# A change to a kernel

A Trainium2 kernel in raw Bass. Each change is traced through the code before it is run; then its result is given, and at the end why.

## The inputs

From the reference program:

~~~python
kernel_name = 'mk_gnn_resnorm_d1_gnn_r8_6ab0a4'
_drawn_inputs = setup_inputs
def setup_inputs(seed: int=0):
    np.random.seed(seed)
    _w = jnp.asarray
    def _rec_inputs():
        import jax
        import jax.numpy as jnp
        _gk = jax.random.key(seed)
        x = -0.0005121 + 1.001 * jax.random.normal(jax.random.fold_in(_gk, 1), (6250, 64), jnp.float32)
        src = jax.random.randint(jax.random.fold_in(_gk, 2), (200000,), 0, 6250, jnp.int32)
        dst = jax.random.randint(jax.random.fold_in(_gk, 3), (200000,), 0, 6250, jnp.int32)
        _o = jnp.argsort(dst, stable=True)
        src = src[_o]
        dst = dst[_o]
        return (x, src, dst)
    x, src, dst = _rec_inputs()
    def _L0_gnn_setup():
        import jax, jax.numpy as jnp
        import numpy as np
        N_NODES = 6250
        N_EDGES = 100000
        IN_CH = 64
        HID = 128
        OUT_CH = 64
        BN_EPS = 1e-05
        key = jax.random.key(seed)
        k = jax.random.split(key, 6)
        x = jax.random.normal(k[0], (N_NODES, IN_CH), dtype=jnp.float32)
        edge_index = jax.random.randint(k[1], (2, N_EDGES), 0, N_NODES, dtype=jnp.int64)
        gamma = jnp.ones((IN_CH,), dtype=jnp.float32)
        beta = jnp.zeros((IN_CH,), dtype=jnp.float32)
        W1 = jax.random.normal(k[2], (2 * IN_CH, HID), dtype=jnp.float32) * 0.05
        b1 = jnp.zeros((HID,), dtype=jnp.float32)
        W2 = jax.random.normal(k[3], (HID, OUT_CH), dtype=jnp.float32) * 0.05
        b2 = jnp.zeros((OUT_CH,), dtype=jnp.float32)
        return {'x': x, 'edge_index': edge_index, 'gamma': gamma, 'beta': beta, 'W1': W1, 'b1': b1, 'W2': W2, 'b2': b2}
    _L0_gnn_all = _L0_gnn_setup()
    _L0_gnn_in = {k: v for k, v in _L0_gnn_all.items() if k in ('gamma', 'beta', 'W1', 'b1', 'W2', 'b2')}
    del _L0_gnn_all
    return {'x': x, 'src': src, 'dst': dst, 'L0_gnn_gamma': _L0_gnn_in['gamma'], 'L0_gnn_beta': _L0_gnn_in['beta'], 'L0_gnn_W1': _L0_gnn_in['W1'], 'L0_gnn_b1': _L0_gnn_in['b1'], 'L0_gnn_W2': _L0_gnn_in['W2'], 'L0_gnn_b2': _L0_gnn_in['b2']}
def setup_inputs(seed=0):
    import zlib
    import numpy as np
    out = dict(_drawn_inputs(seed))
    spreads = {'L0_gnn_gamma': (1.0, 0.2),
     'L0_gnn_beta': (0.0, 0.504),
     'L0_gnn_b1': (0.0, 0.1),
     'L0_gnn_b2': (0.0, 0.1)}
    factors = {}
    for name, (base, spread) in spreads.items():
        noise = np.random.default_rng([zlib.crc32(name.encode()), seed]).standard_normal(out[name].shape)
        drawn = base * np.exp(spread * noise) if base else spread * noise
        out[name] = jnp.asarray(drawn.astype(out[name].dtype))
    for name, factor in factors.items():
        out[name] = (out[name] * factor).astype(out[name].dtype)
    return out
~~~

## The kernel

This version passes the check below. Parts that the changes do not touch are left out, as marked.

~~~python
import concourse.bass as bass
import concourse.mybir as mybir
import numpy as np
from contextlib import ExitStack
def edge_conv_program(nc, x, src, dst, gamma, beta, W1, b1, W2, b2, out):
    f32, i32, bf16 = mybir.dt.float32, mybir.dt.int32, mybir.dt.bfloat16
    ALU, ACT, AX = mybir.AluOpType, mybir.ActivationFunctionType, mybir.AxisListType
    P = 128
    N, C = x.shape
    E = src.shape[0]
    HID = W1.shape[1]
    C1 = C + 1
    TG = 4
    GE = TG * P
    WI = 2
    WE = WI * GE
    SL = 42
    NPC = 3
    SR = SL * NPC
    WB = 7
    NI = -(-E // (2 * WE)) * WI
    NW = -(-(NI // WI) // WB) * WB
    NI = NW * WI
    S = NW * WE
    BASE = (0, E - S)
    TILES = S // P
    SB = 112
    NB = TILES // SB
    PN, TN = P, -(-N // P)
    LR = N - (PN - 1) * TN
    XG = -(-TN // TG)
    TH = -(-TN // 2)
    AG = -(-TH // TG)
    AU = 2 * AG - (TN % 2 if TH % TG == 1 else 0)
    AS = 4
    NOH = 14
    AHEAD = 5
    PICKED = 28
    REST = 8
    NX = 12
    NXB = 8
    NS = 4
    LB = NW - WB
    GROUPS = [(w, w + WB) for w in range(0, LB, WB)] + [(LB, NW - 2), (NW - 2, NW - 1), (NW - 1, NW)]
    ROWS = 64 + SL
    SCALE = -(2.0 ** 112)
    EPS = 1e-5
    FAR = 1.0e6
    GT = -(-E // P)
    ND = 6
    assert C == 64 and HID == P and S <= E < 2 * S and TILES == NB * SB and 0 < LR < TN and PN * TN <= N + SL and TN == 2 * TH - 1 and NW <= P
    assert E - S >= 1 and 2 * S - E >= GE and SB % TG == 0
    total = PICKED * TN
    picked, fill, tiles = [], [], 0
    for k in range(NI):
        if tiles == (len(picked) + 1) * TN:
            picked.append(k + 1)
        want = total * max(k - 1, 0) // (NI - REST) - tiles
        fill.append(max(0, min(want, 9, (len(picked) + 1) * TN - tiles, total - tiles)))
        tiles += fill[k]
    ahead = [min(total, max(sum(fill[0:k + 1]) + AHEAD if k else 0, min(k, 2) * NOH // 2)) for k in range(NI + 1)]
    gathered = [k for k in range(NI) if k not in picked]
    ends = {w1 * WI + 2: (n, w0 % WB, w0 % WB + w1 - w0) for n, (w0, w1) in enumerate(GROUPS)}
    LAST = NI - 3
    first_step = [0] + [k + 1 for k in picked]
    assert len(picked) == PICKED and tiles == total and picked[-1] < LAST and GROUPS[-3][1] * WI + 2 == NI - 2
    assert all(ahead[k] - NOH <= sum(fill[0:k]) for k in range(NI + 1)) and all(fill[k] == 0 for k in range(2))
    def wide_rows(k):
        return k in gathered and gathered.index(k) >= NX
    def wide_slot(i):
        return (i + NX // 2) % NXB
    taken = [k for k in range(NI) if not wide_rows(k)]
    def sides(k):
        return 1 if k == 0 else 2
    def landed(g):
        return 16 * TG * sides(gathered[g])
    def wide_landed(i):
        return 16 * TG * 2 * (i // NXB + 1)
    keys_dram = nc.dram_tensor("keys_dram", [NW, 2 * WE], bf16, kind="Internal").ap()
    reset_dram = nc.dram_tensor("reset_dram", [NW, 2 * WE], bf16, kind="Internal").ap()
    a_dram = nc.dram_tensor("a_dram", [N + SL, NPC, HID], bf16, kind="Internal").ap()
    b_dram = nc.dram_tensor("b_dram", [P * TN, HID], f32, kind="Internal").ap()
    xp_dram = nc.dram_tensor("xp_dram", [N + SL, C], f32, kind="Internal").ap()
    ctx = ExitStack()
    with ctx:
        def sb(name, shape, dt=f32):
            return ctx.enter_context(nc.sbuf_tensor(name, shape, dt))
        def pb(name, shape, dt=f32):
            return ctx.enter_context(nc.psum_tensor(name, shape, dt))
        def sem(name):
            return ctx.enter_context(nc.semaphore(name))
        ident = sb("ident", [P, P])
        ones = sb("ones", [P, P])
        eps_col = sb("eps_col", [P, 1])
        part_col = sb("part_col", [P, 1])
        upper = sb("upper", [P, 1])
        slot0 = sb("slot0", [P, 1])
        slot_row = sb("slot_row", [P, SL])
        slot_rep = sb("slot_rep", [1, SR])
        slot_key = sb("slot_key", [P, 1])
        zeros = sb("zeros", [P, NPC * HID], bf16)
        zeros_f = sb("zeros_f", [P, C])
        src_t = sb("src_t", [P, 2 * NB * P], i32)
        src_ix = sb("src_ix", [P, NB, SB, 2], i32)
        dst_r = sb("dst_r", [NW, 2, WE + 2], i32)
        win_key = sb("win_key", [NW, 2])
        win_pick = sb("win_pick", [NW, 2])
        step_t = sb("step_t", [P, 2, WE + 1])
        order_col = sb("order_col", [NW, 1])
        last_key = sb("last_key", [P, NI, TG, 2])
        first_a = sb("first_a", [1, 2, NW + 1], i32)
        first_o = sb("first_o", [1, 2, NW + 1], i32)
        first_f = sb("first_f", [1, 2, NW + 1])
        span = sb("span", [1, 2, NW])
        order = sb("order", [1, 8])
        in_order = sb("in_order", [1, 1], i32)
        tail_ix = sb("tail_ix", [P, WB], i32)
        tail_f = sb("tail_f", [P, WB])
        tail_far = sb("tail_far", [P, WB])
        xtab = sb("xtab", [P, TN, NPC, C], bf16)
        late = sb("late", [P, 2 * TH * C])
        part = sb("part", [P, C])
        part_sq = sb("part_sq", [P, C])
        w_a = sb("w_a", [P, HID])
        w_b = sb("w_b", [P, HID])
        w_ab = sb("w_ab", [P, HID])
        w_xs = sb("w_xs", [P, HID])
        w2 = sb("w2", [HID, C])
        b1c = sb("b1c", [HID, 1])
        bias1 = sb("bias1", [HID, 1])
        b2b = sb("b2b", [P, C])
        gam = sb("gam", [P, 1])
        bet = sb("bet", [P, 1])
        bn = sb("bn", [P, 6])
        oh = sb("oh", [P, NOH, 2 * GE], bf16)
        node0 = sb("node0", [P, 1])
        minus_key = sb("minus_key", [P, 1])
        xb = sb("xb", [P, NXB, TG, 2, HID])
        kb = sb("kb", [P, NS, 2 * WE], bf16)
        rb = sb("rb", [P, NS, WE], bf16)
        aw = sb("aw", [SR, NS, 2, HID], bf16)
        hid = sb("hid", [HID, 2, 2, GE])
        runmax = sb("runmax", [P, 2, GE])
        xwin = sb("xwin", [ROWS, WB, C])
        bias2 = sb("bias2", [ROWS, WB, C])
        y = sb("y", [ROWS, WB, C])
        norm = sb("norm", [ROWS, 5, WB])
        best = sb("best", [P, 1 + N])
        pair_ix = sb("pair_ix", [P, 2], i32)
        dst_row = sb("dst_row", [1, P], i32)
        col_row = sb("col_row", [1, P], i32)
        msg = sb("msg", [C1, P])
        acc = sb("acc", [P, C1])
        xblk = sb("xblk", [P, C])
        cen_sq = sb("cen_sq", [P, C])
        nrm = sb("nrm", [P, 5])
        yblk = sb("yblk", [P, C])
        src_tv = src_t[:, :].rearrange("p (h b e) -> p h b e", h=2, b=NB)
        src_b = src_t[0:PN, 0:2 * GE]
        xn = late[:, :].rearrange("p (t c) -> p t c", c=C)
        xn_v = late[:, :].rearrange("p (q a) -> p q a", q=TH)
        xf = late[0:C, 0:2 * P]
        node_key = best[0:PN, 0:GE].bitcast(bf16)
        xg = best[:, GE:3 * GE].rearrange("p (u e) -> p u e", u=2)
        onehot = best[0:SR, 3 * GE:5 * GE].bitcast(bf16).rearrange("p (u h e) -> p u h e", u=2, h=2)
        pick = best[:, 5 * GE:5 * GE + 2 * TG * 2 * SL].rearrange("p (u n s) -> p u n s", u=2, s=SL)
        xp = best[:, 7 * GE:9 * GE].rearrange("p (h e) -> p h e", h=2)
        a_st = oh[:, :, :].rearrange("p n e -> p (n e)")[:, 0:2 * AS * TG * NPC * HID]\
            .rearrange("p (s t h w c) -> p s t h w c", s=AS, t=TG, h=2, w=NPC)
        rows = best[:, 10 * GE:10 * GE + 2 * TG * 2 * C1].rearrange("p (u n c) -> p u n c", u=2, c=C1)
        xs = xb[:, :, :, :, :].rearrange("p u t h c -> p (u t h c)").rearrange("p (u t h c) -> p u t h c", t=TG, h=2, c=C)
        a_slots = oh[:, :, :].rearrange("p n e -> p (n e)").bitcast(f32)[:, 0:AS * TG * NPC * HID]\
            .rearrange("p (s e) -> p s e", s=AS)
        b_st = [xb[:, NX // 2 + g, :, :, :] for g in range(2)] + \
            [a_slots[:, g, 0:TG * 2 * HID].rearrange("p (t h c) -> p t h c", t=TG, h=2) for g in (3, 0, 1, 2)] + [xb[:, NX // 2, :, :, :]]
        pair = xs[:, 0, 0, :, :]
        down = best[0:NW, 7 * GE:7 * GE + WE + 1].bitcast(bf16).rearrange("p (h e) -> p h e", h=2)
        a_rows = a_st[:, :, :, :, :, :].rearrange("p s t h w c -> p s (t h) (w c)")
        keys = hid[0:NW, 0, :, :].rearrange("p h e -> p (h e)").bitcast(bf16).rearrange("p (h e) -> p h e", h=2)
        reset = hid[0:NW, 1, :, :].rearrange("p h e -> p (h e)").bitcast(bf16).rearrange("p (h e) -> p h e", h=2)
        step = step_t[0:NW, :, :]
        sums = step_t[:, :, :].rearrange("p h e -> p (h e)")[0:ROWS, 0:WB * C].rearrange("p (w c) -> p w c", c=C)
        res, cen = part[:, :], part_sq[:, :]
        xt = best[:, 0:TH * PN]
        xt_v = xt.rearrange("p (q e) -> p q e", e=PN)
        fold = best[:, TH * PN:TH * PN + P]
        stat = best[:, TH * PN + P:TH * PN + P + 16]
        squares = kb[:, :, :].rearrange("p s e -> p (s e)").bitcast(f32)[:, 0:TH * PN]
        src_f = rb[:, :, :].rearrange("p s e -> p (s e)").bitcast(f32)[0:SB, 0:2 * NB * P]\
            .rearrange("p (h b e) -> p h b e", h=2, b=NB)
        last_r = best[0:NW, 8 * GE:8 * GE + 2 * WE].rearrange("p (h e) -> p h e", h=2)
        ps_x = pb("ps_x", [P, GE])
        ps_h = pb("ps_h", [HID, 2, GE])
        ps_mr = pb("ps_mr", [P, GE])
        ps_acc = pb("ps_acc", [P, GE])
        ps_g = pb("ps_g", [P, 2, GE])
        ps_k = pb("ps_k", [P, GE])
        acc_v = ps_acc[0:ROWS, 0:WB * C1].rearrange("p (w c) -> p w c", c=C1)
        slots_ps = ps_acc[:, GE - SL:GE]
        slots_v = slots_ps.rearrange("p (a n) -> p a n", a=1).to_broadcast([P, TG * 2, SL])
        ps_xt = [ps_x, ps_k]
        ps_a = [ps_x, ps_mr, ps_k, ps_g[:, 1, :]]
        ps_order = ps_acc[0:1, 0:1]
        node_keys_ps = ps_k[0:PN, :].bitcast(bf16)
        ps_sum = ps_g[:, 0, 0:1]
        ps_var = ps_g[:, 0, 1:2]
        ps_bias = ps_g[:, 0, 2:3]
        ps_slot = ps_mr[0:SR, 0:1]
        ps_tail = ps_mr[0:ROWS, 0:WB + 1]
        last_keys_ps = ps_acc[:, 0:TG * NW]
        ps_src = [ps_h[:, 0, :], ps_h[:, 1, :]]
        X_PARTS = [(0, 3 * TG), (3 * TG, TH)]
        SRC_GROUPS = [(1, 3), (3, 5), (5, NB)]
        LAST_GROUPS = [(i, h) for i in range(WI) for h in range(2)]
        consts_ready, ones_ready, zeros_ready = sem("consts_ready"), sem("ones_ready"), sem("zeros_ready")
        cols_ready = sem("cols_ready")
        x_hi, x_rest, x_mid, x_lo = sem("x_hi"), sem("x_rest"), sem("x_mid"), sem("x_lo")
        src_first, src_in, dst_in = sem("src_first"), sem("src_in"), sem("dst_in")
        x_in = [sem(f"x_in{n}") for n in range(2)]
        fold_sum_ready, warm, x_pads_ready, xt_pads_ready = sem("fold_sum_ready"), sem("warm"), sem("x_pads_ready"), sem("xt_pads_ready")
        win_in, par_in = sem("win_in"), sem("par_in")
        pads_ready = sem("pads_ready")
        src_f_ready, src_ps, src_ix_ready = sem("src_f_ready"), sem("src_ps"), sem("src_ix_ready")
        xt_ps, xt_sb = sem("xt_ps"), sem("xt_sb")
        part_ready, sum_ps, mean_ready, sq_ready, var_ps = sem("part_ready"), sem("sum_ps"), sem("mean_ready"), sem("sq_ready"), sem("var_ps")
        std_in, std_ready, fold_ready, bias_ps, weights_ready = sem("std_in"), sem("std_ready"), sem("fold_ready"), sem("bias_ps"), sem("weights_ready")
        keys_ready, reset_ready, step_ready = sem("keys_ready"), sem("reset_ready"), sem("step_ready")
        last_r_ready, last_ps, last_ready = sem("last_r_ready"), sem("last_ps"), sem("last_ready")
        order_ready, order_ps, flag_ready = sem("order_ready"), sem("order_ps"), sem("flag_ready")
        slot_ps, slot_key_ready = sem("slot_ps"), sem("slot_key_ready")
        firsts_ready, tail_ps, tail_ready = sem("firsts_ready"), sem("tail_ps"), sem("tail_ready")
        a_ps, a_hi, a_rest, a_mid, a_lo = sem("a_ps"), sem("a_hi"), sem("a_rest"), sem("a_mid"), sem("a_lo")
        a_out = [sem(f"a_out{s}") for s in range(AS)]
        b_ps, b_even, b_odd, b_first, b_out = sem("b_ps"), sem("b_even"), sem("b_odd"), sem("b_first"), sem("b_out")
        keys_out, xp_out = sem("keys_out"), sem("xp_out")
        dve_step = sem("dve_step")
        rows_in = [sem(f"rows_in{u}") for u in range(NX)]
        wide_in = [sem(f"wide_in{u}") for u in range(NXB)]
        wide_ps = sem("wide_ps")
        key_in = [sem(f"key_in{s}") for s in range(NS)]
        rst_in = [sem(f"rst_in{s}") for s in range(NS)]
        aw_in = [sem(f"aw_in{s}") for s in range(NS)]
        xwin_in = sem("xwin_in")
        src_b_in, node_key_ready, node_ps = sem("src_b_in"), sem("node_key_ready"), sem("node_ps")
        oh_ready, segment_ps = sem("oh_ready"), sem("segment_ps")
        distance, onehot_ready, pick_ready = sem("distance"), sem("onehot_ready"), sem("pick_ready")
        x_ps, x_sb = sem("x_ps"), sem("x_sb")
        hid_ps, hid_sb = sem("hid_ps"), sem("hid_sb")
        msg_ps, turn_ps, run_ready = sem("msg_ps"), sem("turn_ps"), sem("run_ready")
        rows_sb = sem("rows_sb")
        acc_ps, added = sem("acc_ps"), sem("added")
        end_step, end_sq, end_std, xwin_used = sem("end_step"), sem("end_sq"), sem("end_std"), sem("xwin_used")
        y_ready, y_out, tail_out = sem("y_ready"), sem("y_out"), sem("tail_out")
        g_in, g_pair_in, g_x_ps, g_x_sb = sem("g_in"), sem("g_pair_in"), sem("g_x_ps"), sem("g_x_sb")
        g_hid_ps, g_hid_sb, g_msg_ps, g_msg = sem("g_hid_ps"), sem("g_hid_sb"), sem("g_msg_ps"), sem("g_msg")
        g_col, g_merged, g_block, g_acc_ps, g_acc_sb = sem("g_col"), sem("g_merged"), sem("g_block"), sem("g_acc_ps"), sem("g_acc_sb")
        g_step, g_sq, g_std, g_x_in, g_y, g_out = sem("g_step"), sem("g_sq"), sem("g_std"), sem("g_x_in"), sem("g_y"), sem("g_out")
        block = ctx.enter_context(nc.Block())
        def overlapped(ap, start, rows_, width, stride):
            return bass.AP(tensor=ap.tensor, offset=start, ap=[[stride, rows_], [1, width]])
        def unit_tiles(u):
            return min(TG, (TN + 1 - u % 2) // 2 - u // 2 * TG)
        def node_blocks(eng, body):
            with eng.Fori(0, N // P) as b:
                body(b, b * P)
            if N % P:
                body(N // P, N - P)
        def edge_tiles(eng, body):
            with eng.Fori(0, E // P) as i:
                body(i, i * P)
            if E % P:
                body(E // P, E - P)
        @block.sync
        def _(sp):
            for h in range(2):
                tiles = src[BASE[h]:BASE[h] + S].rearrange("(b q e) -> q b e", q=SB, e=P)
                sp.dma_start(src_tv[0:SB, h, 0, :], tiles[:, 0, :]).then_inc(src_first, 16)
            nodes = x[0:(PN - 1) * TN, :].rearrange("(p t) c -> p t c", t=TN)
            rest = x[(PN - 1) * TN:N, :].rearrange("(p t) c -> p t c", p=1)
            for n, (q0, q1) in enumerate(X_PARTS):
                t0, t1 = 2 * q0, min(2 * q1, TN)
                if n == 1:
                    sp.wait_ge(x_pads_ready, 2)
                for p0, p1 in ((0, 112), (112, PN - 1)):
                    sp.dma_start(xn[p0:p1, t0:t1, :], nodes[p0:p1, t0:t1, :]).then_inc(x_in[n], 16)
                sp.dma_start(xn[PN - 1:PN, t0:min(t1, LR), :], rest[:, t0:min(t1, LR), :]).then_inc(x_in[n], 16)
            sp.wait_ge(pads_ready, 2)
            sp.dma_start(dst_r[0:1, 0, 1:WE + 2], overlapped(dst, 0, 1, WE + 1, WE)).then_inc(dst_in, 16)
            sp.dma_start(dst_r[1:97, 0, :], overlapped(dst, WE - 1, 96, WE + 2, WE)).then_inc(dst_in, 16)
            sp.dma_start(dst_r[97:NW, 0, :], overlapped(dst, 97 * WE - 1, NW - 97, WE + 2, WE)).then_inc(dst_in, 16)
            sp.dma_start(dst_r[0:96, 1, :], overlapped(dst, E - S - 1, 96, WE + 2, WE)).then_inc(dst_in, 16)
            sp.dma_start(dst_r[96:NW - 1, 1, :], overlapped(dst, E - S + 96 * WE - 1, NW - 97, WE + 2, WE)).then_inc(dst_in, 16)
            sp.dma_start(dst_r[NW - 1:NW, 1, 0:WE + 1], overlapped(dst, E - WE - 1, 1, WE + 1, WE)).then_inc(dst_in, 16)
            for h in range(2):
                tiles = src[BASE[h]:BASE[h] + S].rearrange("(b q e) -> q b e", q=SB, e=P)
                sp.dma_start(src_tv[0:SB, h, 1:NB, :], tiles[:, 1:NB, :]).then_inc(src_in, 16)
            def load_src(m):
                if m > 0:
                    sp.wait_ge(node_key_ready, m)
                for h in range(2):
                    e0 = BASE[h] + picked[m] * GE
                    sp.dma_start(src_b[:, h * GE:(h + 1) * GE],
                                 src[e0:e0 + GE].rearrange("(a e) -> a e", a=1).to_broadcast([PN, GE])).then_inc(src_b_in, 16)
            sp.wait_ge(keys_ready, 2)
            sp.dma_start(keys_dram, keys[:, :, :].rearrange("w h e -> w (h e)")).then_inc(keys_out, 16)
            sp.wait_ge(reset_ready, 1)
            sp.dma_start(reset_dram, reset[:, :, :].rearrange("w h e -> w (h e)")).then_inc(keys_out, 16)
            sp.wait_ge(zeros_ready, 2)
            sp.dma_start(a_dram[PN * TN:N + SL, :, :].rearrange("n w c -> n (w c)"), zeros[0:N + SL - PN * TN, :]).then_inc(keys_out, 16)
            sp.dma_start(xp_dram[N:N + SL, :], zeros_f[0:SL, :]).then_inc(xp_out, 16)
            sp.wait_ge(src_f_ready, 2)
            load_src(0)
            def load_keys(w):
                s = w % NS
                sp.dma_start(kb[0:SR, s, :], keys_dram[w:w + 1, :].to_broadcast([SR, 2 * WE])).then_inc(key_in[s], 16)
            def load_resets(w):
                s = w % NS
                pair = bass.AP(tensor=reset_dram.tensor, offset=w * 2 * WE, ap=[[WE, 2], [0, C], [1, WE]])
                sp.dma_start(rb[:, s, :], pair).then_inc(rst_in[s], 16)
            table = a_dram[0:PN * TN, :, :].rearrange("(p t) w c -> p t (w c)", t=TN)
            for g in range(AG):
                t0, t1 = 2 * g * TG, min(TN, 2 * g * TG + 2 * TG)
                sp.wait_ge(a_lo, min(2 * g + 2, AU))
                for p0, p1 in ((0, 112), (112, PN)):
                    sp.dma_start(table[p0:p1, t0:t1, :], a_rows[p0:p1, g % AS, 0:t1 - t0, :])\
                        .then_inc(a_out[g % AS], 16)
                if g == 4:
                    sp.wait_ge(keys_out, 48)
                    sp.wait_ge(sq_ready, 1)
                    load_keys(0)
                    sp.wait_ge(src_ix_ready, 5)
                    load_resets(0)
            b_table = b_dram.rearrange("(p t) c -> p t c", t=TN)
            for g in range(AG):
                t0, t1 = 2 * g * TG, min(TN, 2 * g * TG + 2 * TG)
                sp.wait_ge(b_even, g + 1)
                sp.wait_ge(b_odd, min(g + 1, AU - AG))
                for p0, p1 in ((0, 112), (112, PN)):
                    sp.dma_start(b_table[p0:p1, t0:t1, :], b_st[g][p0:p1, :, :, :].rearrange("p t h c -> p (t h) c")[:, 0:t1 - t0, :])\
                        .then_inc(b_first if g == 0 else b_out, 16)
            sp.wait_ge(flag_ready, 1)
            windowed = sp.value_load(in_order[0:1, 0:1], min_val=0, max_val=1)
            def starts(ap, last):
                _, firsts = nc.values_load_multi_w_load_instructions(
                    ap, engines=[mybir.EngineType.SP], min_val=0, max_val=last,
                    skip_runtime_bounds_check_because="in_order is set only where every start lies in 0..last")
                return firsts
            def load_table(w):
                s = w % NS
                firsts = starts(first_a[0:1, :, w], N)
                for h in range(2):
                    sp.dma_start(aw[:, s, h, :], a_dram[bass.ds(firsts[h], SL), :, :].rearrange("n w c -> (n w) c")).then_inc(aw_in[s], 16)
            def load_window(w):
                load_keys(w)
                load_table(w)
                load_resets(w)
            def load_nodes(b):
                if b > 0:
                    sp.wait_ge(xwin_used, b)
                for h in range(2):
                    firsts = starts(first_o[0:1, h, b * WB:(b + 1) * WB], N)
                    for p in range(WB):
                        sp.dma_start(xwin[h * 64:h * 64 + SL, p, :], xp_dram[bass.ds(firsts[p], SL), :]).then_inc(xwin_in, 16)
            def store_nodes(b):
                sp.wait_ge(y_ready, b + 1)
                for w in range(b * WB, (b + 1) * WB):
                    if w > 0:
                        sp.wait_ge(y_out, 32 * w)
                    firsts = starts(first_o[0:1, :, w], N - SL)
                    for h in range(2):
                        sp.dma_start(out[bass.ds(firsts[h], SL), :], y[h * 64:h * 64 + SL, w % WB, :]).then_inc(y_out, 16)
            with sp.If(windowed == 1):
                sp.wait_ge(weights_ready, 2)
                for s in range(AS):
                    sp.wait_ge(a_out[s], 32 * len(range(s, AG, AS)))
                load_table(0)
                for w in range(1, NS):
                    load_window(w)
                load_src(1)
                xw = 96 * (N // 96)
                sp.dma_start(xp_dram[0:xw, :].rearrange("(p t) c -> p (t c)", p=96),
                             x[0:xw, :].rearrange("(p t) c -> p (t c)", p=96)).then_inc(xp_out, 16)
                sp.dma_start(xp_dram[xw:N, :], x[xw:N, :]).then_inc(xp_out, 16)
                sp.wait_ge(xp_out, 48)
                load_nodes(0)
                segment = 2
                for w in range(NW):
                    sp.wait_ge(run_ready, (w + 1) * WI)
                    if w + NS < NW:
                        load_window(w + NS)
                    if segment < PICKED and (w + 1) * WI > first_step[segment - 1] - 5:
                        load_src(segment)
                        segment += 1
                    if w >= WB and w % WB == 1:
                        load_nodes(w // WB)
                    if w >= WB and w % WB == 2:
                        store_nodes(w // WB - 1)
                sp.wait_ge(y_out, 32 * LB)
                sp.wait_ge(tail_out, 16 * WB)
            with sp.Else():
                sp.wait_ge(xp_out, 16)
                sp.wait_ge(b_first, 32)
                sp.wait_ge(b_out, 32 * (AG - 1))
                sp.wait_ge(key_in[0], 16)
                sp.wait_ge(rst_in[0], 16)
                for s in range(AS):
                    sp.wait_ge(a_out[s], 32 * len(range(s, AG, AS)))
                def node_block(b, first):
                    sp.wait_ge(g_step, b * 6 + 2)
                    sp.dma_start(xblk[:, :], x[bass.ds(first, P), :]).then_inc(g_x_in, 16)
                    sp.wait_ge(g_y, b + 1)
                    sp.dma_start(out[bass.ds(first, P), :], yblk[:, :]).then_inc(g_out, 16)
                node_blocks(sp, node_block)
                sp.wait_ge(g_out, 16 + 16 * -(-N // P))
        @block.gpsimd
        def _(pool):
            pool.memset(ident[:, :], 0.0).then_inc(consts_ready, 1)
            pool.wait_ge(consts_ready, 1)
            pool.affine_select(out=ident[:, :], in_=ident[:, :], compare_op=ALU.not_equal, fill=1.0, base=0,
                               pattern=[[-1, P]], channel_multiplier=1).then_inc(consts_ready, 1)
            pool.iota(slot_row[:, :], pattern=[[1, SL]], base=1, channel_multiplier=0,
                      allow_small_or_imprecise_dtypes=True).then_inc(consts_ready, 1)
            pool.iota(slot_rep[:, :], pattern=[[1, SL], [0, NPC]], base=1, channel_multiplier=0,
                      allow_small_or_imprecise_dtypes=True).then_inc(consts_ready, 1)
            pool.iota(part_col[:, :], pattern=[[0, 1]], base=0, channel_multiplier=1,
                      allow_small_or_imprecise_dtypes=True).then_inc(consts_ready, 1)
            def gather(g):
                k = gathered[g]
                b, q = divmod(k * TG, SB)
                for t in range(TG):
                    for h in range(sides(k)):
                        pool.indirect_dma_start(xs[:, g, t, h, :], None, x[:, :],
                                                bass.IndirectOffsetOnAxis(ap=src_ix[:, b, q + t, h:h + 1], axis=0))\
                            .then_inc(rows_in[g], 16)
            def gather_wide(i):
                k = gathered[NX + i]
                u = wide_slot(i)
                if i == 0:
                    pool.wait_ge(b_first, 32)
                    pool.wait_ge(b_out, 32 * (AG - 1))
                if i >= NXB:
                    pool.wait_ge(wide_ps, i - NXB + 1)
                elif i >= NXB - NX // 2:
                    pool.wait_ge(x_ps, 2 * u + 2)
                b, q = divmod(k * TG, SB)
                for t in range(TG):
                    for h in range(2):
                        pool.indirect_dma_start(xb[:, u, t, h, :], None, b_dram[:, :],
                                                bass.IndirectOffsetOnAxis(ap=src_ix[:, b, q + t, h:h + 1], axis=0))\
                            .then_inc(wide_in[u], 16)
            pool.wait_ge(src_ix_ready, 2)
            for g in range(NX):
                gather(g)
            pool.wait_ge(flag_ready, 1)
            windowed = pool.value_load(in_order[0:1, 0:1], min_val=0, max_val=1)
            with pool.If(windowed == 1):
                pool.wait_ge(src_ix_ready, 5)
                for i in range(len(gathered) - NX):
                    gather_wide(i)
                def scatter(p):
                    pool.indirect_dma_start(out[:, :], bass.IndirectOffsetOnAxis(ap=tail_ix[0:ROWS, p:p + 1], axis=0),
                                            y[:, p, :], None, bounds_check=N - 1, oob_is_err=False).then_inc(tail_out, 16)
                pool.wait_ge(tail_ready, 1)
                pool.wait_ge(y_ready, LB // WB + 1)
                pool.wait_ge(y_out, 32 * LB)
                for p in range(WB - 2):
                    scatter(p)
                for p in range(WB - 2, WB):
                    pool.wait_ge(y_ready, len(GROUPS) - WB + p + 1)
                    scatter(p)
            with pool.Else():
                for u in range(NX):
                    pool.wait_ge(rows_in[u], landed(u))
                def edge_tile(i, first):
                    loaded = pool.to_reg(i * 48 + 48)
                    pool.wait_ge(src_ix_ready, 2)
                    pool.wait_ge(g_in, loaded)
                    for side in range(2):
                        pool.indirect_dma_start(pair[:, side, :], None, x[:, :],
                                                bass.IndirectOffsetOnAxis(ap=pair_ix[:, side:side + 1], axis=0)).then_inc(g_pair_in, 16)
                edge_tiles(pool, edge_tile)
        @block.scalar
        def _(act):
            act.wait_ge(pads_ready, 3)
            act.dma_start(first_a[:, 0, :], bass.AP(tensor=dst.tensor, offset=0, ap=[[0, 1], [WE, NW + 1], [1, 1]]),
                          allow_slow_non_contiguous=True).then_inc(win_in, 16)
            act.dma_start(first_a[:, 1, 0:NW], bass.AP(tensor=dst.tensor, offset=E - S, ap=[[0, 1], [WE, NW], [1, 1]]),
                          allow_slow_non_contiguous=True).then_inc(win_in, 16)
            for h in range(2):
                act.dma_start(w_b[h * C:(h + 1) * C, :], W1[C:2 * C, :]).then_inc(par_in, 16)
                act.dma_start(gam[h * C:(h + 1) * C, :], gamma.rearrange("(c a) -> c a", a=1)).then_inc(par_in, 16)
                act.dma_start(bet[h * C:(h + 1) * C, :], beta.rearrange("(c a) -> c a", a=1)).then_inc(par_in, 16)
                act.dma_start(w_a[h * C:(h + 1) * C, :], W1[0:C, :]).then_inc(par_in, 16)
            act.dma_start(w2[:, :], W2).then_inc(par_in, 16)
            act.dma_start(b1c[:, :], b1.rearrange("(c a) -> c a", a=1)).then_inc(par_in, 16)
            act.dma_start(b2b[:, :], b2.rearrange("(a c) -> a c", a=1).to_broadcast([P, C])).then_inc(par_in, 16)
            act.sem_inc(g_out, 16)
            act.sem_inc(g_acc_sb, 1)
            act.sem_inc(g_step, 6)
            act.wait_ge(ones_ready, 2)
            act.activation(bn[:, 2:3], eps_col[:, :], ACT.Sqrt).then_inc(warm, 1)
            for g in range(AG):
                q0, q1 = g * TG, min(TH, g * TG + TG)
                act.wait_ge(xt_ps, g + 1)
                act.activation(xt[:, q0 * PN:q1 * PN], ps_xt[g % 2][:, 0:(q1 - q0) * PN], ACT.Copy, accum_out=stat[:, g:g + 1])\
                    .then_inc(xt_sb, 1)
            act.wait_ge(mean_ready, 1)
            act.wait_ge(xt_pads_ready, 4)
            act.activation(squares, xt, ACT.Square, bias=stat[:, AG + 1:AG + 2], accum_out=stat[:, AG + 2:AG + 3]).then_inc(sq_ready, 1)
            def x_hi_piece(g):
                t0, t1 = g * TG, min(TN, g * TG + TG)
                act.activation(xtab[0:PN, t0:t1, 0, :], xn[0:PN, t0:t1, :], ACT.Copy).then_inc(x_hi, 1)
            for g in range(4):
                x_hi_piece(g)
            act.wait_ge(warm, 1)
            act.wait_ge(std_in, 1)
            act.activation(bn[:, 2:3], bn[:, 1:2], ACT.Sqrt).then_inc(std_ready, 1)
            def split_hi(u):
                n = unit_tiles(u)
                act.wait_ge(a_ps, u // 2 + 1)
                if u >= 2 * AS and u % 2 == 0:
                    act.wait_ge(a_out[u // 2 % AS], 32 * (u // (2 * AS)))
                act.activation(a_st[0:PN, u // 2 % AS, 0:n, u % 2, 0, :],
                               ps_a[u % 4][0:PN, 0:n * HID].rearrange("p (t c) -> p t c", c=HID), ACT.Copy).then_inc(a_hi, 1)
            def split_mid(u):
                n = unit_tiles(u)
                act.wait_ge(a_rest, u + 1)
                act.activation(a_st[0:PN, u // 2 % AS, 0:n, u % 2, 1, :],
                               ps_a[u % 4][0:PN, 0:n * HID].rearrange("p (t c) -> p t c", c=HID), ACT.Copy).then_inc(a_mid, 1)
            act.wait_ge(step_ready, 1)
            act.activation(down[:, :, :], step[:, :, :], ACT.Relu, scale=-1.0, accum_out=order_col[:, :]).then_inc(order_ready, 1)
            split_hi(0)
            for u in range(AU):
                if u + 1 < AU:
                    split_hi(u + 1)
                split_mid(u)
            for g in range(AG):
                n = min(TG, TH - g * TG)
                act.wait_ge(b_ps, g + 1)
                if g >= 2:
                    act.wait_ge(a_out[(AG + g - 2) % AS], 32 * len(range((AG + g - 2) % AS, AG, AS)))
                if g == AG - 1:
                    act.wait_ge(b_first, 32)
                act.activation(b_st[g][0:PN, 0:n, 0, :], ps_a[2 * (AG + g) % 4][0:PN, 0:n * HID].rearrange("p (t c) -> p t c", c=HID),
                               ACT.Copy).then_inc(b_even, 1)
            last_v = last_key[:, :, :, :].rearrange("p (w i) t h -> p t w i h", i=WI)
            def last_piece(n, i, h):
                act.wait_ge(last_ps, n + 1)
                act.activation(last_v[:, :, :, i, h], last_keys_ps.rearrange("p (t w) -> p t w", w=NW), ACT.Copy).then_inc(last_ready, 1)
            def node_keys(m):
                act.wait_ge(src_b_in, 32 * m + 32)
                if m > 0:
                    act.wait_ge(node_ps, m)
                act.activation(node_key, src_b, ACT.Identity, bias=node0[0:PN, :]).then_inc(node_key_ready, 1)
            def window_onehot(k):
                w, i = divmod(k, WI)
                s = w % NS
                if i == 0:
                    act.wait_ge(key_in[s], 16 * (w // NS + 1))
                act.activation(onehot[:, k % 2, :, :],
                               kb[0:SR, s, :].rearrange("p (h e) -> p h e", h=2)[:, :, i * GE:(i + 1) * GE],
                               ACT.Abs, bias=minus_key[0:SR, :]).then_inc(distance, 1)
                act.wait_ge(distance, k + 1)
                act.activation(onehot[:, k % 2, :, :], onehot[:, k % 2, :, :], ACT.Relu, bias=ones[0:SR, 0:1],
                               scale=-1.0).then_inc(onehot_ready, 1)
            act.wait_ge(cols_ready, 2)
            act.wait_ge(keys_out, 48)
            act.wait_ge(b_ps, AG)
            window_onehot(0)
            node_keys(0)
            for g in range(4, XG):
                x_hi_piece(g)
            act.wait_ge(weights_ready, 2)
            act.wait_ge(flag_ready, 1)
            windowed = act.value_load(in_order[0:1, 0:1], min_val=0, max_val=1)
            with act.If(windowed == 1):
                def x_mid_piece(g):
                    t0, t1 = g * TG, min(TN, g * TG + TG)
                    act.wait_ge(x_rest, g + 1)
                    act.activation(xtab[0:PN, t0:t1, 1, :], xn[0:PN, t0:t1, :], ACT.Copy).then_inc(x_mid, 1)
                def norm_square(n, c0, c1):
                    act.wait_ge(end_step, n * ND + 4)
                    if n > 0:
                        act.wait_ge(y_out, 32 * WB * min(n, LB // WB))
                    act.activation(y[:, c0:c1, :], bias2[:, c0:c1, :], ACT.Square).then_inc(end_sq, 1)
                def norm_std(n, c0, c1):
                    act.wait_ge(end_step, n * ND + 5)
                    act.activation(norm[:, 3, c0:c1], norm[:, 2, c0:c1], ACT.Sqrt, bias=eps_col[0:ROWS, :], scale=1.0 / C).then_inc(end_std, 1)
                def take_x(k):
                    act.wait_ge(x_ps, gathered.index(k) + 1)
                    act.activation(xg[:, k % 2, :], ps_x[:, :], ACT.Copy).then_inc(x_sb, 1)
                def take_picked(k):
                    act.wait_ge(segment_ps, picked.index(k) + 1)
                    act.activation(xp, ps_g[:, :, :], ACT.Copy).then_inc(x_sb, 1)
                def take_rows(j):
                    act.wait_ge(turn_ps, j + 1)
                    act.activation(rows[:, j % 2, :, 0:C], ps_mr[:, :].rearrange("p (t c) -> p t c", c=C),
                                   ACT.Copy).then_inc(rows_sb, 1)
                def hidden(k):
                    act.wait_ge(hid_ps, k + 1)
                    act.activation(hid[:, k % 2, :, :], ps_h[:, :, :], ACT.Relu, bias=bias1[:, :]).then_inc(hid_sb, 1)
# ... lines 602 to 639 left out
                def edge_tile(i, first):
                    act.wait_ge(g_merged, i * P + 1)
                    act.dma_start(pair_ix[:, 0:1], src[bass.ds(first, P)].rearrange("(p a) -> p a", a=1)).then_inc(g_in, 16)
                    act.dma_start(pair_ix[:, 1:2], dst[bass.ds(first, P)].rearrange("(p a) -> p a", a=1)).then_inc(g_in, 16)
                    act.dma_start(dst_row[:, :], dst[bass.ds(first, P)].rearrange("(a e) -> a e", a=1)).then_inc(g_in, 16)
                    act.wait_ge(g_x_ps, i + 1)
                    act.activation(xf, ps_x[0:C, 0:2 * P], ACT.Copy).then_inc(g_x_sb, 1)
                    act.wait_ge(g_hid_ps, i + 1)
                    act.activation(hid[:, 0, 0, 0:P], ps_h[:, 0, 0:P], ACT.Relu, bias=bias1[:, :]).then_inc(g_hid_sb, 1)
                edge_tiles(act, edge_tile)
                def node_block(b, first):
                    act.wait_ge(g_acc_ps, b + 1)
                    act.wait_ge(g_step, b * 6 + 1)
                    act.activation(acc[:, :], ps_acc[:, 0:C1], ACT.Copy).then_inc(g_acc_sb, 1)
                    act.wait_ge(g_step, b * 6 + 11)
                    act.activation(cen_sq[:, :], cen[:, :], ACT.Square, accum_out=nrm[:, 2:3]).then_inc(g_sq, 1)
                    act.wait_ge(g_sq, b + 1)
                    act.activation(nrm[:, 3:4], nrm[:, 2:3], ACT.Sqrt, bias=eps_col[:, :], scale=1.0 / C).then_inc(g_std, 1)
                node_blocks(act, node_block)
        @block.vector
        def _(dve):
            done = [0]
            def chain(ins):
                done[0] += 1
                ins.then_inc(dve_step, 1)
                dve.wait_ge(dve_step, done[0])
# ... lines 666 to 723 left out
            def split_rest(u):
                n = unit_tiles(u)
                bank = ps_a[u % 4][0:PN, 0:n * HID].rearrange("p (t c) -> p t c", c=HID)
                dve.wait_ge(a_hi, u + 1)
                dve.tensor_tensor(bank, bank, a_st[0:PN, u // 2 % AS, 0:n, u % 2, 0, :], ALU.subtract).then_inc(a_rest, 1)
            def split_lo(u):
                n = unit_tiles(u)
                bank = ps_a[u % 4][0:PN, 0:n * HID].rearrange("p (t c) -> p t c", c=HID)
                dve.wait_ge(a_mid, u + 1)
                dve.tensor_tensor(a_st[0:PN, u // 2 % AS, 0:n, u % 2, 2, :], bank, a_st[0:PN, u // 2 % AS, 0:n, u % 2, 1, :],
                                  ALU.subtract).then_inc(a_lo, 1)
            def take_src(n):
                b0, b1 = SRC_GROUPS[n]
                dve.wait_ge(src_ps, n + 2)
                dve.tensor_copy(src_ix[:, b0:b1, :, :],
                                ps_src[(n + 1) % 2][:, 0:(b1 - b0) * 2 * SB].rearrange("p (b h q) -> p b q h", h=2, q=SB))\
                    .then_inc(src_ix_ready, 1)
# ... lines 741 to 795 left out
            with dve.If(windowed == 1):
                def take_nodes(m):
                    dve.wait_ge(node_key_ready, m + 1)
                    if m > 0:
                        dve.wait_ge(oh_ready, m * TN)
                    dve.tensor_copy(ps_k[0:PN, :], node_key.bitcast(f32)).then_inc(node_ps, 1)
                    dve.wait_ge(node_ps, m + 1)
                def x_rest_piece(g):
                    t0, t1 = g * TG, min(TN, g * TG + TG)
                    dve.wait_ge(x_hi, g + 1)
                    dve.tensor_tensor(xn[0:PN, t0:t1, :], xn[0:PN, t0:t1, :], xtab[0:PN, t0:t1, 0, :], ALU.subtract).then_inc(x_rest, 1)
                def x_lo_piece(g):
                    t0, t1 = g * TG, min(TN, g * TG + TG)
                    dve.wait_ge(x_mid, g + 1)
                    dve.tensor_tensor(xtab[0:PN, t0:t1, 2, :], xn[0:PN, t0:t1, :], xtab[0:PN, t0:t1, 1, :], ALU.subtract).then_inc(x_lo, 1)
                def node_onehot(n):
                    if n % TN == 0:
                        take_nodes(n // TN)
                    dve.tensor_scalar(oh[0:PN, n % NOH, :], node_keys_ps, n % TN + 0.5, None, ALU.is_equal).then_inc(oh_ready, 1)
                def add_bias(n, c0, c1):
                    wn = c1 - c0
                    dve.tensor_tensor(bias2[:, c0:c1, :], acc_v[:, c0:c1, C:C1].to_broadcast([ROWS, wn, C]),
                                      b2b[0:ROWS, :].rearrange("p (a c) -> p a c", a=1).to_broadcast([ROWS, wn, C]),
                                      ALU.mult).then_inc(added, 1)
                    dve.wait_ge(added, n * 2 + 1)
                    dve.tensor_tensor(sums[:, c0:c1, :], acc_v[:, c0:c1, 0:C], bias2[:, c0:c1, :], ALU.add).then_inc(added, 1)
# ... lines 822 to 836 left out
                def norm_var(n, c0, c1):
                    dve.wait_ge(end_sq, n + 1)
                    dve.tensor_reduce(norm[:, 2, c0:c1], y[:, c0:c1, :], AX.X, ALU.add).then_inc(end_step, 1)
                def norm_scale(n, c0, c1):
                    wn = c1 - c0
                    dve.wait_ge(end_std, n + 1)
                    dve.reciprocal(norm[:, 4, c0:c1], norm[:, 3, c0:c1]).then_inc(end_step, 1)
                    dve.wait_ge(end_step, n * ND + 6)
                    dve.tensor_tensor(y[:, c0:c1, :], bias2[:, c0:c1, :],
                                      norm[:, 4, c0:c1].rearrange("p (w a) -> p w a", a=1).to_broadcast([ROWS, wn, C]),
                                      ALU.mult).then_inc(y_ready, 1)
                n = 0
                for k in range(NI + 3):
                    upto = ahead[min(k, NI)]
                    early = max(n, upto - 4)
                    if k == NI + 2:
                        dve.wait_ge(acc_ps, 1)
                    elif k >= 2:
                        dve.wait_ge(turn_ps, k - 1)
                    if k in ends:
# ... lines 857 to 939 left out
        def _(pe):
# ... lines 941 to 962 left out
            def transpose_src(n):
                b0, b1 = SRC_GROUPS[n]
                for b in range(b0, b1):
                    for h in range(2):
                        c0 = ((b - b0) * 2 + h) * SB
                        last = pe.transpose(ps_src[(n + 1) % 2][:, c0:c0 + SB], src_f[:, h, b, :], ident[0:SB, 0:SB])
                last.then_inc(src_ps, 1)
            def table_tiles(g):
                q0, q1 = g * TG, min(TH, g * TG + TG)
                if g >= 2:
                    pe.wait_ge(a_lo, 2 * g - 2)
                for q in range(q0, q1):
                    for h in range(min(2, TN - 2 * q)):
                        last = pe.matmul(ps_a[(2 * g + h) % 4][0:PN, (q - q0) * HID:(q - q0 + 1) * HID],
                                         xt[h * C:(h + 1) * C, q * PN:(q + 1) * PN], w_ab[h * C:(h + 1) * C, :], start=True, stop=True)
                last.then_inc(a_ps, 1)
# ... lines 979 to 1021 left out
            with pe.If(windowed == 1):
                def wide(n):
                    t = n % TN
                    for h in range(2):
                        last = pe.matmul(ps_g[:, h, :], xtab[0:PN, t, 0:2, :].rearrange("p w c -> p (w c)"),
                                         oh[0:PN, n % NOH, h * GE:(h + 1) * GE], start=t == 0, stop=t == TN - 1)
                    if t == TN - 1:
                        last.then_inc(segment_ps, 1)
                def narrow(n):
                    for h in range(2):
                        pe.matmul(ps_g[h * C:(h + 1) * C, h, :], xtab[0:PN, n % TN, 2, :],
                                  oh[0:PN, n % NOH, h * GE:(h + 1) * GE], start=False, stop=False)
                def select(n, upto):
                    if n < upto and n % TN == 0:
                        parts = (wide, narrow)
                    else:
                        parts = (narrow, wide)
                    for m in range(n, upto):
                        if m < TN and (m % TG == 0 or m == n):
                            pe.wait_ge(x_lo, m // TG + 1)
                        pe.wait_ge(oh_ready, m + 1)
                        parts[0](m)
                    for m in range(n, upto):
                        parts[1](m)
                def last_piece(m, i, h):
                    pe.wait_ge(last_r_ready, h + 1)
                    if m >= 1:
                        pe.wait_ge(last_ready, m)
                    for t in range(TG):
                        e0 = (i * TG + t) * P
                        last = pe.transpose(last_keys_ps[:, t * NW:(t + 1) * NW], last_r[:, h, e0:e0 + P], ident[0:NW, 0:NW])
                    last.then_inc(last_ps, 1)
                def rows_across(k):
                    g = gathered.index(k)
                    pe.wait_ge(rows_in[g], landed(g))
                    for t in range(TG):
                        last = pe.transpose(ps_x[:, t * P:(t + 1) * P], xs[:, g, t, :, :].rearrange("p h c -> p (h c)"), ident[:, :])
                    last.then_inc(x_ps, 1)
                pe.wait_ge(zeros_ready, 4)
                rows_across(0)
                def messages(j):
                    for h in range(2):
                        last = pe.matmul(ps_mr[h * C:(h + 1) * C, :], w2[:, :], hid[:, j % 2, h, :], start=True, stop=True)
                    last.then_inc(msg_ps, 1)
                def turn(j):
                    pe.wait_ge(run_ready, j + 1)
                    for t in range(TG):
                        last = pe.transpose(ps_mr[:, t * P:(t + 1) * P], runmax[:, j % 2, t * P:(t + 1) * P], ident[:, :])
                    last.then_inc(turn_ps, 1)
                def rows_wide(k):
                    i = gathered.index(k) - NX
                    u = wide_slot(i)
                    pe.wait_ge(wide_in[u], wide_landed(i))
                    for h in range(2):
                        for t in range(TG):
                            last = pe.matmul(ps_h[:, h, t * P:(t + 1) * P], xb[:, u, t, h, :], ident[:, :], is_transpose=True,
                                             start=t == 0, stop=False)
                    last.then_inc(wide_ps, 1)
                def hidden_dst(k):
                    w, i = divmod(k, WI)
                    s = w % NS
                    if i == 0:
                        pe.wait_ge(aw_in[s], 32 * (w // NS + 1))
                    for h in range(2):
                        last = pe.matmul(ps_h[:, h, :], aw[:, s, h, :], onehot[:, k % 2, h, :], start=not wide_rows(k), stop=wide_rows(k))
                    if wide_rows(k):
                        last.then_inc(hid_ps, 1)
                def hidden_src(k):
                    for h in range(2):
                        if k in picked:
                            last = pe.matmul(ps_h[:, h, :], w_xs[:, :], xp[:, h, :], start=False, stop=True)
                        else:
                            last = pe.matmul(ps_h[:, h, :], w_xs[h * C:(h + 1) * C, :], xg[h * C:(h + 1) * C, k % 2, :],
                                             start=False, stop=True)
                    last.then_inc(hid_ps, 1)
                def sums_of(j):
                    w, i = divmod(j, WI)
                    p = w % WB
                    pe.wait_ge(pick_ready, j + 1)
                    for t in range(TG):
                        for h in range(2):
                            last = pe.matmul(ps_acc[h * 64:h * 64 + SL, p * C1:(p + 1) * C1], pick[:, j % 2, t * 2 + h, :],
                                             rows[:, j % 2, t * 2 + h, :], start=(i == 0 and t == 0),
                                             stop=(i == WI - 1 and t == TG - 1))
                    if j == NI - 1:
                        last.then_inc(acc_ps, 1)
                def hidden_layer(k):
                    if wide_rows(k):
                        rows_wide(k)
                        hidden_dst(k)
                    else:
                        hidden_dst(k)
                        hidden_src(k)
                def older(k):
                    if k >= 2:
                        pe.wait_ge(rows_sb, k - 1)
                    messages(k - 1)
                    if k >= 2:
                        sums_of(k - 2)
# ... lines 1121 to 1174 left out
                def node_block(b, first):
                    pe.wait_ge(g_acc_sb, b + 1)
                    pe.wait_ge(g_block, b + 1)
                    pe.transpose(ps_acc[:, 0:C1], msg[:, :], ident[0:C1, 0:C1]).then_inc(g_acc_ps, 1)
                node_blocks(pe, node_block)
_INS = ["x", "src", "dst", "L0_gnn_gamma", "L0_gnn_beta", "L0_gnn_W1", "L0_gnn_b1", "L0_gnn_W2", "L0_gnn_b2"]
def kernel(**inputs):
# ... lines 1182 to 1185 left out
    for name in _INS:
        a = np.ascontiguousarray(inputs[name])
        arrays[f"in_{name}"] = a
        args.append(nc.dram_tensor(f"in_{name}", a.shape, mybir.dt.from_np(a.dtype), kind="ExternalInput").ap())
    out = nc.dram_tensor("out_0", inputs["x"].shape, mybir.dt.float32, kind="ExternalOutput").ap()
# ... lines 1191 to 1194 left out
~~~

## The check

Each version is built for the chip and then run in the instruction-level simulator with its race detector on. The run must end, and the outputs must be finite and agree with the reference within bounds. A version can fail by a data race, a semaphore race, a deadlock, NaN or inf, wrong values, a read of memory that it has not written, or a refusal by the build. The simulator fills memory that was never written with NaN and refuses most reads of bytes that still belong to an earlier tile.

## Change 1, to the kernel above

~~~diff
--- before.py
+++ after.py
@@ -155,6 +155,7 @@
         cen_sq = sb("cen_sq", [P, C])
         nrm = sb("nrm", [P, 5])
         yblk = sb("yblk", [P, C])
+        spacer = sb("spacer", [P, 1])
         src_tv = src_t[:, :].rearrange("p (h b e) -> p h b e", h=2, b=NB)
         src_b = src_t[0:PN, 0:2 * GE]
         xn = late[:, :].rearrange("p (t c) -> p t c", c=C)
@@ -251,6 +252,7 @@
         acc_ps, added = sem("acc_ps"), sem("added")
         end_step, end_sq, end_std, xwin_used = sem("end_step"), sem("end_sq"), sem("end_std"), sem("xwin_used")
         y_ready, y_out, tail_out = sem("y_ready"), sem("y_out"), sem("tail_out")
+        spaced = sem("spaced")
         g_in, g_pair_in, g_x_ps, g_x_sb = sem("g_in"), sem("g_pair_in"), sem("g_x_ps"), sem("g_x_sb")
         g_hid_ps, g_hid_sb, g_msg_ps, g_msg = sem("g_hid_ps"), sem("g_hid_sb"), sem("g_msg_ps"), sem("g_msg")
         g_col, g_merged, g_block, g_acc_ps, g_acc_sb = sem("g_col"), sem("g_merged"), sem("g_block"), sem("g_acc_ps"), sem("g_acc_sb")
@@ -424,6 +426,11 @@
                       allow_small_or_imprecise_dtypes=True).then_inc(consts_ready, 1)
             pool.iota(part_col[:, :], pattern=[[0, 1]], base=0, channel_multiplier=1,
                       allow_small_or_imprecise_dtypes=True).then_inc(consts_ready, 1)
+            handshakes = [0]
+            def space():
+                pool.memset(spacer[:, :], 0.0).then_inc(spaced, 1)
+                handshakes[0] += 1
+                pool.wait_ge(spaced, handshakes[0])
             def gather(g):
                 k = gathered[g]
                 b, q = divmod(k * TG, SB)
@@ -432,6 +439,7 @@
                         pool.indirect_dma_start(xs[:, g, t, h, :], None, x[:, :],
                                                 bass.IndirectOffsetOnAxis(ap=src_ix[:, b, q + t, h:h + 1], axis=0))\
                             .then_inc(rows_in[g], 16)
+                        space()
             def gather_wide(i):
                 k = gathered[NX + i]
                 u = wide_slot(i)
@@ -448,6 +456,7 @@
                         pool.indirect_dma_start(xb[:, u, t, h, :], None, b_dram[:, :],
                                                 bass.IndirectOffsetOnAxis(ap=src_ix[:, b, q + t, h:h + 1], axis=0))\
                             .then_inc(wide_in[u], 16)
+                        space()
             pool.wait_ge(src_ix_ready, 2)
             for g in range(NX):
                 gather(g)
~~~

### Trace

1. The hunks in order.
 - SBUF: a new fp32 tensor `spacer` of shape [P, 1] is allocated after `yblk`.
 - Semaphores: a new one, `spaced`, is allocated after `tail_out`.
 - GpSimd: a Python counter `handshakes = [0]` and a helper `space()` are added. The helper issues a memset of `spacer` that increments `spaced` by 1, then a wait on the running count.
 - `gather`: `space()` is called after every indirect DMA into `xs`.
 - `gather_wide`: `space()` is called after every indirect DMA into `xb`.

2. Does `spacer` still fit? The sizes give NI = 196, NW = 98, TN = 49, TH = 25. In bytes per partition, the large tensors are `xb` 32768, `oh` 28672, `best` 25004, `xtab` 18816, `kb` 16384, `late` 12800, `dst_r` 8208, `step_t` 8200, `rb` 8192, `hid` 8192, `src_t` 7168, `src_ix` 6272, `last_key` 6272 and `runmax` 4096, which come to 191044.
 - Then `xwin`, `bias2`, `y` 5376; `aw` 2048; four weight tables 2048; `ident` and `ones` 1024; `zeros` and `zeros_f` 1024; three `first_*` 2376; `span` 784; `slot_row` and `slot_rep` 672. These add 15352, giving 206396.
 - `part`, `part_sq`, `w2`, `b2b`, `xblk`, `cen_sq`, `yblk` at 256 each are 1792; `dst_row`, `col_row`, `msg` 1536; `acc` 260; `norm` 140; the remaining small columns 236. The total is 210360.
 - The Trainium skill's SBUF page gives about 208 KiB usable. Rounding every tensor up to 32 bytes adds 648, making 211008. A further 32 makes 211040, so about 1,800 bytes remain.

3. Is there a semaphore left? The printed list sums to 144 names, arrays included (`x_in` 2, `rows_in` 12, `wide_in` 8, and 4 each for `a_out`, `key_in`, `rst_in`, `aw_in`). With `spaced` it is 145, below the 256 on the core, of which some are reserved.

4. Is the new instruction legal? A memset of a [128, 1] fp32 SBUF tensor on GpSimd has the same form as `pool.memset(ident[:, :], 0.0)`. There is no PSUM operand. `spacer` is never read, so unwritten bytes cannot be seen through it, and no view aliases it.

5. First trips of `gather`. With `gathered[0]` = 0, `sides(0)` = 1, so g = 0 issues 4 DMAs and 4 handshakes. The first memset raises `spaced` to 1 and `pool.wait_ge(spaced, 1)` follows; the second goes to 2 with a wait for 2. Groups 1 to 11 issue 8 each, so after `gather(11)` the count is 4 + 88 = 92. The helper increments `handshakes[0]` before the wait is built, so each wait asks for exactly the increments already issued.

6. Can two memsets of `spacer` race? Every memset is followed by a wait on its own completion increment, before the next GpSimd instruction. The write is therefore ordered before the next write. One engine alone increments `spaced`, with one increment outstanding at a time, so no other increment can satisfy a wait.

7. Does the counter survive `pool.If(windowed == 1)`? The code before it always runs and leaves 92. There are 196 - 28 = 168 gathered steps, of which 156 are wide, giving 156 × 8 = 1248 further handshakes. The first wide one waits for 93; a middle one, i = 78, starts at 92 + 624 + 1 = 717; the last waits for 1340. In the `Else` branch neither helper is called, so `spaced` stays at 92 and nobody waits on it. The magnitude is under that of `y_out`, which already reaches 32 × 91 = 2912.

8. Could the extra waits close a cycle? Each handshake depends on a GpSimd memset only, whose completion needs no other engine. `gather_wide` still waits on `b_first`, `b_out`, `x_ps` or `wide_ps` before its DMAs, and the handshakes come after each DMA is issued. DMA completion is not awaited there. Later GpSimd work only starts later; no printed producer waits for anything GpSimd issues past the point where it stands.

9. Does delaying the gathers expose a consumer? `rows_across` waits on `landed(g)`: 64 for g = 0, 128 for others. `rows_wide` waits on `wide_landed(i)`, 128 per use of a slot. Both `then_inc` calls stay attached to the DMAs, so late data simply holds TensorE. Refilling a wide slot at i = 8 still needs `wide_ps` ≥ 1, so reuse remains guarded by the same line. The left-out parts are other engines' bodies and the build call; the hunks alter no line there.

10. Weighing: no fault was found. The riskiest new access is the repeated overwrite of `spacer`, closed by `pool.wait_ge(spaced, handshakes[0])`. The added cost is time on GpSimd only, and the results should be unchanged. The forecast is a pass.

Verdict before the run: it passes the check (chance of passing: 95 in 100).

### Result

The version passed the check. It also gave the right result on a Trainium2 chip.

## Why change 1 passed

A near version failed with a semaphore race:

~~~text
SemaphoreRace: Pool (I-4938) waits for semaphore $166 rows_in0 >= 16, which can be met by Pool (I-4932) (incremented it to 16) and also by Pool (I-4935) (incremented it to 32): on hardware the wait may pass after either.
~~~

From that version to this one (the hunks that bear on the fault; 2 others are left out):

~~~diff
--- before.py
+++ after.py
@@ -425,4 +427,9 @@
             pool.iota(part_col[:, :], pattern=[[0, 1]], base=0, channel_multiplier=1,
                       allow_small_or_imprecise_dtypes=True).then_inc(consts_ready, 1)
+            handshakes = [0]
+            def space():
+                pool.memset(spacer[:, :], 0.0).then_inc(spaced, 1)
+                handshakes[0] += 1
+                pool.wait_ge(spaced, handshakes[0])
             def gather(g):
                 k = gathered[g]
@@ -430,12 +437,8 @@
                 for t in range(TG):
                     for h in range(sides(k)):
-                        n = t * sides(k) + h
-                        if n >= 2:
-                            pool.wait_ge(rows_in[g], 16 * (n - 1))
-                        elif g > 0:
-                            pool.wait_ge(rows_in[g - 1], landed(g - 1) - 16 * (1 - n))
                         pool.indirect_dma_start(xs[:, g, t, h, :], None, x[:, :],
                                                 bass.IndirectOffsetOnAxis(ap=src_ix[:, b, q + t, h:h + 1], axis=0))\
                             .then_inc(rows_in[g], 16)
+                        space()
             def gather_wide(i):
                 k = gathered[NX + i]
@@ -451,12 +454,8 @@
                 for t in range(TG):
                     for h in range(2):
-                        n = t * 2 + h
-                        if n >= 2:
-                            pool.wait_ge(wide_in[u], wide_landed(i) - landed(1) + 16 * (n - 1))
-                        elif i > 0:
-                            pool.wait_ge(wide_in[wide_slot(i - 1)], wide_landed(i - 1) - 16 * (1 - n))
                         pool.indirect_dma_start(xb[:, u, t, h, :], None, b_dram[:, :],
                                                 bass.IndirectOffsetOnAxis(ap=src_ix[:, b, q + t, h:h + 1], axis=0))\
                             .then_inc(wide_in[u], 16)
+                        space()
             pool.wait_ge(src_ix_ready, 2)
             for g in range(NX):
~~~

The fragile place is pacing among gathers that share one semaphore. The deciding rule is stated by the message and by the Trainium skill's DMA page: with two DMAs in flight on one semaphore, a partial count does not say which has landed.

In the near version, g = 0 has `sides(k)` = 1. It issues n = 0 and n = 1 without a wait, then runs `pool.wait_ge(rows_in[g], 16 * (n - 1))` at n = 2, a wait for 16. Both earlier gathers raise `rows_in0`, so I-4932 (to 16) or I-4935 (to 32) can meet the wait of I-4938. The removed waits on `wide_in` have the same form; the message does not name them.

Here `space()` paces by `spaced` instead. One memset adds 1 and `pool.wait_ge(spaced, handshakes[0])` asks for exactly that count before the next memset, so a single increment is outstanding.

The gathers are still awaited, but only at totals. `rows_across` uses `landed(g)`, 64 for g = 0 and 128 otherwise. `rows_wide` uses `wide_landed(i)`, and from i = 8 a slot is refilled only after `pool.wait_ge(wide_ps, i - NXB + 1)`, so no later gather can supply an earlier total.

The trace in hindsight. The forecast was right. Step 6 decided it: one engine, one increment outstanding, every wait at the exact count. Step 9 closed the other half, that consumers wait for whole totals and refills still wait for `wide_ps`. Step 10's cost of "time on GpSimd only" is too narrow, since step 9 itself lets late data hold TensorE. The recount gives 4 + 88 = 92 handshakes, 156 × 8 = 1248 more and a last wait for 1340; 145 semaphores; 211040 bytes, leaving about 1,800. The call order of `hidden_layer` on TensorE lies in left-out lines, on which steps 8 and 9 lean. The result settles the doubts about space, semaphores and a cycle. The chip run agrees for that run.

To carry over. When gathers that share a completion semaphore are paced, check whether any wait asks for less than the total then in flight while nothing orders the uncounted increments after the counted ones; a separate counter with one increment outstanding, awaited exactly, avoids that ambiguity.
